# A change to a kernel

A Trainium2 kernel in raw Bass. Each change is traced through the code before it is run; then its result is given, and at the end why.

## The inputs

From the reference program:

~~~python
kernel_name = 'mk_hybrid_d2_jaxref_r8_e9aa1a'
~~~

The reference program's inputs, by name, type and shape:

~~~text
L0_attn_a_x: float32 [8, 512, 128]
L0_attn_a_Wq: float32 [128, 128]
L0_attn_a_bq: float32 [128]
L0_attn_a_Wk: float32 [128, 128]
L0_attn_a_bk: float32 [128]
L0_attn_a_Wv: float32 [128, 128]
L0_attn_a_bv: float32 [128]
L0_attn_a_Wo: float32 [128, 128]
L0_attn_a_bo: float32 [128]
L0_attn_b_W_qkv: float32 [128, 384]
L0_attn_b_u_qkv: float32 [384]
L0_attn_b_sigma_qkv: float32 [1]
L0_attn_b_W_proj: float32 [128, 128]
L0_attn_b_u_proj: float32 [128]
L0_attn_b_sigma_proj: float32 [1]
L0_ffn_Wr: float32 [128, 8]
L0_ffn_W1: float32 [8, 128, 512]
L0_ffn_W2: float32 [8, 512, 128]
L1_attn_a_norm1_w: float32 [128]
L1_attn_a_norm2_w: float32 [128]
L1_attn_a_g_wq: float32 [128, 128]
L1_attn_a_g_kv_down: float32 [128, 32]
L1_attn_a_g_k_up: float32 [32, 32]
L1_attn_a_g_v_up: float32 [32, 32]
L1_attn_a_g_wo: float32 [128, 128]
L1_attn_a_l_wq: float32 [128, 128]
L1_attn_a_l_wk: float32 [128, 32]
L1_attn_a_l_wv: float32 [128, 32]
L1_attn_a_l_wo: float32 [128, 128]
L1_attn_b_Wu: float32 [256, 128]
L1_attn_b_bu: float32 [256]
L1_attn_b_Wv: float32 [256, 128]
L1_attn_b_bv: float32 [256]
L1_attn_b_Wo: float32 [128, 256]
L1_attn_b_bo: float32 [128]
L1_attn_b_zero: float32 [8, 1]
L1_attn_b_pos: float32 [8, 255]
L1_ffn_qweights: int32 [6, 128, 128]
L1_ffn_scales: float32 [6, 128, 8]
L1_ffn_biases: float32 [6, 128]
L1_ffn_lora_a: float32 [6, 32, 128]
L1_ffn_lora_b: float32 [6, 128, 32]
L1_ffn_ln_gamma: float32 [3, 128]
L1_ffn_ln_beta: float32 [3, 128]
~~~

## The kernel

This version passes the check below. Parts that the changes do not touch are left out, as marked.

~~~python
from contextlib import ExitStack
import numpy as np
import concourse.bass as bass
from concourse import mybir
F32 = mybir.dt.float32
BF16 = mybir.dt.bfloat16
FP16 = mybir.dt.float16
I32 = mybir.dt.int32
U32 = mybir.dt.uint32
ALU = mybir.AluOpType
ACT = mybir.ActivationFunctionType
AX = mybir.AxisListType
P = 128
B, S = 8, 512
T = S // P
# ... lines 16 to 26 left out
        self.sem, self.per, self.lead = sem, per, lead
    def at(self, n, c=None):
        c = self.per if c is None else c
        return n * self.per + (self.lead * self.per + c)
# ... lines 31 to 39 left out
    def at(self, n, p, c=None):
        c = self.per if c is None else c
        return n * (self.per // 2) + (self.lead * self.per + c - p * (self.per // 2))
# ... lines 43 to 50 left out
    def sb(self, name, shape, dt):
        return self.ctx.enter_context(self.nc.sbuf_tensor(f"{self.name}_{name}", shape, dt))
    def counter(self, name, per=1, lead=0):
        self.sems.append(self.ctx.enter_context(self.nc.semaphore(f"{self.name}_{name}")))
        s = Signal(self.sems[-1], per, lead)
        if lead:
            self.credits.append(s)
        return s
# ... lines 59 to 61 left out
        for sem in s.sems if lead else []:
# ... lines 63 to 88 left out
def tiles(n):
    return bass.ds(n * T, T)
def keep_awake(pe, k, o, times, start=True):
    for _ in range(times):
        pe.matmul(o, k.nothing, k.onesb.unsqueeze(1).to_broadcast([P, T, P]), start=start, stop=True, skip_group_check=True)
# ... lines 94 to 103 left out
class Norm:
    PER = {"layer": 2, "rms": 4, "layer_rms": 4}
    def __init__(self, st, res, eps, kind, second=None, second_steps=0, keep=None, out=None):
# ... lines 107 to 122 left out
    def stats(self, dve, n, p):
        steps = Steps(dve, self.stats_done, n)
        for j in range(T):
            ins = dve.bn_stats(self.sums[:, p, j, :], self.res[:, bass.ds(n * T + j, 1), :].rearrange("p a b -> p (a b)"))
        steps.did(ins)
        steps.settle()
        for j in range(T):
            ins = dve.bn_aggr(self.mv[:, p, j, :], self.sums[:, p, j, :])
        steps.did(ins)
        steps.end()
# ... lines 133 to 139 left out
        steps = Steps(pool, self.pool_steps, n)
# ... lines 141 to 158 left out
    def first_out(self, n, p, j):
        if self.keep is None:
            return self.out[:, p, j, :]
        return self.keep[:, bass.ds(n * T + j, 1), :].rearrange("p a b -> p (a b)")
    def apply(self, dve, n, p, free, free_at):
# ... lines 164 to 168 left out
        for j in range(T):
            x = self.res[:, bass.ds(n * T + j, 1), :].rearrange("p a b -> p (a b)")
# ... lines 171 to 183 left out
class Feed:
    def __init__(self, st, k, norm, turned_bank):
        self.norm, self.k, self.bank = norm, k, turned_bank
# ... lines 187 to 189 left out
    def vector(self, dve, n, p):
        self.norm.apply(dve, n, p, self.turned, self.turned.at(n - 2))
        self.norm.stats(dve, n + 1, 1 - p)
# ... lines 193 to 199 left out
    def scalar(self, act, n, p, users, users_at):
        if self.norm.out2 is not None:
            self.norm.apply_second(act, n, p, self.turned, self.turned.at(n - 2))
        act.wait_ge(self.turned.sem, self.turned.at(n))
# ... lines 204 to 210 stand in the diff
    def routed(m):
        return 0 <= m < B - 1
    with Stage(nc, "lin") as st:
        bank = [k.ps[:, i, :] for i in range(8)]
        ps_x, ps_q, ps_kv, ps_sum, ps_out = bank[0], bank[1], k.ps[:, 2:4, :], bank[4], bank[7]
# ... lines 216 to 258 left out
        def _(sp):
            derived.load_first(sp)
# ... lines 261 to 266 stand in the diff
                pool.wait_ge(stats_done.sem, stats_done.at(n))
                need(pool, powered, powered.at(n - 1))
# ... lines 269 to 275 left out
            derived.clear_rows(pool)
            pool.memset(minus_half[:, :], -0.5).then_inc(ones_set.sem, 1)
            pool.wait_ge(ones_set.sem, 1)
            derived.rest_rows(pool)
# ... lines 280 to 284 left out
            derived.wait_first(pool)
# ... lines 286 to 288 left out
            for n in range(2, STEP_COUNT):
                scatters = 2 * T if 0 <= n - 4 < route.full else 0
                if scatters:
                    route.number(pool, n - 4)
                for i in range(scatters // 2):
                    route.scatter(pool, n - 4, i)
                if routed(n - 2):
# ... lines 296 to 301 stand in the diff
                act.wait_ge(powered.sem, powered.at(n))
                need(act, x_turned, x_turned.at(n - 2))
                for j in range(T):
                    ins = act.activation(entry[:, n % 2, j, :], k.x[:, n * T + j, :], ACT.Identity, bias=shift[:, n, j:j + 1],
                                         scale=rstd[:, n, j:j + 1])
                ins.then_inc(normed.sem, 1)
# ... lines 308 to 311 left out
            def exponent_q(n):
                act.wait_ge(q_ready.sem, q_ready.at(n))
                need(act, phi, phi.at(n - 1, 2))
                act.activation(eq[:, :], ps_q, ACT.Exp, bias=k.bq).then_inc(eq_ready.sem, 1)
# ... lines 316 to 322 left out
            def copy_quotients(n):
                act.wait_ge(q_turned.sem, q_turned.at(n))
                need(act, out_ready, out_ready.at(n - 2))
                act.activation(aT[:, n % 2, :], ps_sum, ACT.Copy).then_inc(aT_ready.sem, 1)
            derived.split_rows(act)
            apply(0)
            derived.wait_first(act)
            for n in range(STEP_COUNT):
                if n < B:
                    copy_xT(n)
                if routed(n - 3):
                    route.apply(act, n - 3)
                if n < B:
                    exponent_q(n)
                if routed(n - 4):
                    route.exponent(act, n - 4)
# ... lines 339 to 341 left out
                if n + 1 < B:
                    apply(n + 1)
# ... lines 344 to 350 left out
        def _(pe):
# ... lines 352 to 357 left out
            def project(n):
# ... lines 359 to 362 left out
                pe.matmul(ps_q, k.WqT, xT[:, n % 2, :], start=True, stop=True).then_inc(q_ready.sem, 1)
# ... lines 364 to 369 left out
            def sums(n):
# ... lines 371 to 373 left out
                for j in range(T):
                    ins = pe.matmul(ps_sum[:, 0:QUOT], phik[:, n % 2, j, :], vone[:, n % 2, j, :], start=(j == 0), stop=(j == T - 1))
# ... lines 376 to 382 left out
            def output(n):
                pe.wait_ge(divided.sem, divided.at(n))
                for j in range(T):
                    ins = pe.transpose(ps_sum[:, j * P:(j + 1) * P], quot[:, j, :], k.ident)
# ... lines 387 to 393 left out
            derived.wait_first(pe)
            derived.wait_rows(pe)
            pe.wait_ge(ones_set.sem, 3)
            for n in range(STEP_COUNT):
# ... lines 398 to 403 left out
                if routed(n - 4):
                    route.rank(pe, n - 4, ps_x)
# ... lines 406 to 413 left out
                if routed(n - 3):
                    last = min(n, B - 1)
# ... lines 416 to 421 stand in the diff
                derived.wait_x(dve, n)
                need(dve, stats_done, stats_done.at(n - 1))
                for j in range(T):
                    ins = dve.bn_stats(bn[:, j, :], k.x[:, n * T + j, :])
                ins.then_inc(stats_done.sem, 1)
                dve.wait_ge(stats_done.sem, stats_done.at(n, 1))
                for j in range(T):
                    ins = dve.bn_aggr(mv[:, n, j, :], bn[:, j, :])
                ins.then_inc(stats_done.sem, 1)
            def phi_q(n):
                dve.wait_ge(eq_ready.sem, eq_ready.at(n))
                need(dve, phi, phi.at(n - 1))
                dve.tensor_scalar(rq[:, :], ps_q, k.bq, 0.0, ALU.add, ALU.max).then_inc(phi.sem, 1)
# ... lines 435 to 445 left out
            def mask(n):
                dve.wait_ge(sums_ready.sem, sums_ready.at(n))
                need(dve, numden_ready, numden_ready.at(n - 2))
                dve.tensor_tensor(kvbd[:, n % 2, :], ps_sum[:, 0:QUOT], k.headmask2, ALU.mult).then_inc(masked.sem, 1)
# ... lines 450 to 466 left out
            for n in range(4):
                stats(n)
            derived.wait_first(dve)
            for n in range(STEP_COUNT):
                if 0 <= n - 2 < B:
                    add(n - 2)
                if routed(n - 4):
                    route.read_logits(dve, n - 4, ps_q)
                if n in (1, 2):
                    stats(2 * n + 2)
                    stats(2 * n + 3)
# ... lines 478 to 485 left out
                if routed(n - 4):
                    route.gates(dve, n - 4)
                    route.aim(dve, n - 4, ps_x)
# ... lines 489 to 491 left out
                    phi_k(n)
# ... lines 493 to 500 stand in the diff
REGION = REGION_TILES * P
RING = 12
EXACT = 2 * NT
STEPS = EXACT + E - 1
IDLE = STEPS - EXACT
SORTED_ROWS = E * REGION + IDLE * P
# ... lines 507 to 510 left out
class Routing:
    def __init__(self, st, k, depth, idle, full):
        self.st, self.k, self.depth, self.idle, self.full = st, k, depth, idle, full
        self.sure = full * 2 * T - (E - 1)
        self.row = st.sb("row", [P, depth, T, 2, ROW], F32)
# ... lines 516 to 536 left out
        self.fill = st.sb("fill", [P, E + idle, ROW], F32)
# ... lines 538 to 547 left out
        self.steps = st.counter("route_steps", 13)
        self.ranks_ready = st.counter("ranks_ready")
        self.dest_set = st.counter("dest_set")
        self.scattered = [Signal(k.rows_scattered[p], 2 * T * 16, k.batches_scattered[p]) for p in range(depth)]
        for m in range(B):
# ... lines 553 to 558 stand in the diff
    def early_tiles(self, st):
        self.edge_i = st.sb("edge_i", [1, 2, E], I32)
# ... lines 561 to 572 left out
        self.expert_of = st.sb("expert_of", [1, STEPS], I32)
        self.tile_of = st.sb("tile_of", [1, STEPS], I32)
    def rest_tiles(self, st):
        after = STEPS - self.sure
# ... lines 577 to 599 left out
    def stats(self, dve, m):
        if m > 0:
            dve.wait_ge(self.powered.sem, self.powered.at(m - 1))
        for j in range(T):
            ins = dve.bn_stats(self.bn[:, j, :], self.k.x[:, m * T + j, :])
        ins.then_inc(self.stats_done.sem, 1)
        dve.wait_ge(self.stats_done.sem, self.stats_done.at(m, 1))
        for j in range(T):
            ins = dve.bn_aggr(self.mv[:, j, :], self.bn[:, j, :])
        ins.then_inc(self.stats_done.sem, 1)
        dve.wait_ge(self.stats_done.sem, self.stats_done.at(m, 2))
        dve.tensor_scalar(self.tmp[:, :], self.mv[:, :, 1], 1e-5, None, ALU.add)
        dve.tensor_scalar(self.minus_mean[:, :], self.mv[:, :, 0], -1.0, None, ALU.mult).then_inc(self.stats_done.sem, 1)
# ... lines 613 to 619 left out
    def apply(self, act, m):
        act.wait_ge(self.powered.sem, self.powered.at(m))
        self.gone(act, m - self.depth)
        for j in range(T):
            ins = act.activation(self.row[:, m % self.depth, j, 0, 0:P], self.k.x[:, m * T + j, :], ACT.Identity, bias=self.shift[:, j:j + 1],
                                 scale=self.rstd[:, j:j + 1])
        ins.then_inc(self.normed.sem, 1)
# ... lines 627 to 644 left out
    def read_logits(self, dve, m, bank):
        dve.wait_ge(self.logits_ready.sem, self.logits_ready.at(m))
        if m > 0:
            dve.wait_ge(self.steps.sem, self.steps.at(m - 1))
        dve.tensor_copy(self.logit[:, :, :], bank[:, 0:T * E].rearrange("p (j e) -> p j e", j=T)).then_inc(self.steps.sem, 1)
    def choose(self, dve, m):
        self.choose_best(dve, m)
        self.choose_index(dve, m)
        self.choose_hot(dve, m)
    def choose_best(self, dve, m):
        dve.wait_ge(self.steps.sem, self.steps.at(m, self.LOGIT))
        for j in range(T):
            ins = dve.max(self.best[:, j, :], self.logit[:, j, :])
        ins.then_inc(self.steps.sem, 1)
    def choose_index(self, dve, m):
        dve.wait_ge(self.steps.sem, self.steps.at(m, self.BEST))
        for j in range(T):
            ins = dve.max_index(self.index[:, j, :], self.best[:, j, :], self.logit[:, j, :])
        ins.then_inc(self.steps.sem, 1)
        if m > 0:
            dve.wait_ge(self.e2_ready.sem, self.e2_ready.at(m - 1))
        dve.tensor_tensor(self.gap[:, :], self.best[:, :, 1], self.best[:, :, 0], ALU.subtract).then_inc(self.gap_ready.sem, 1)
    def choose_hot(self, dve, m):
        dve.wait_ge(self.steps.sem, self.steps.at(m, self.INDEX))
        dve.tensor_copy(self.indexf[:, :, :], self.index[:, :, 0:2].rearrange("p j s -> p s j")).then_inc(self.steps.sem, 1)
        dve.wait_ge(self.steps.sem, self.steps.at(m, self.NUMBER))
        iota = self.k.iota.unsqueeze(1).unsqueeze(1).to_broadcast([P, 2, T, E])
        dve.tensor_tensor(self.hot[:, :, :, :], iota, self.indexf[:, :, :].unsqueeze(3).to_broadcast([P, 2, T, E]),
                          ALU.is_equal).then_inc(self.steps.sem, 1)
        dve.wait_ge(self.steps.sem, self.steps.at(m, self.HOT))
        if m > 0:
            dve.wait_ge(self.ranks_ready.sem, self.ranks_ready.at(m - 1))
        dve.tensor_tensor(self.taken[:, 0:T, :], self.hot[:, 0, :, :], self.hot[:, 1, :, :], ALU.add).then_inc(self.steps.sem, 1)
    def exponent(self, act, m):
        act.wait_ge(self.gap_ready.sem, self.gap_ready.at(m))
        if m > 0:
            act.wait_ge(self.steps.sem, self.steps.at(m - 1, self.SECOND_GATE))
        act.activation(self.e2[:, :], self.gap[:, :], ACT.Exp).then_inc(self.e2_ready.sem, 1)
    def gates(self, dve, m):
        dve.wait_ge(self.e2_ready.sem, self.e2_ready.at(m))
        dve.tensor_scalar(self.one_plus[:, :], self.e2[:, :], 1.0, None, ALU.add).then_inc(self.steps.sem, 1)
        dve.wait_ge(self.steps.sem, self.steps.at(m, self.ONE_PLUS))
        self.gone(dve, m - self.depth)
        dve.reciprocal(self.row[:, m % self.depth, :, 0, GATE_COL], self.one_plus[:, :]).then_inc(self.steps.sem, 1)
        dve.wait_ge(self.steps.sem, self.steps.at(m, self.FIRST_GATE))
        dve.tensor_tensor(self.row[:, m % self.depth, :, 1, GATE_COL], self.e2[:, :], self.row[:, m % self.depth, :, 0, GATE_COL], ALU.mult).then_inc(self.steps.sem, 1)
    def rank(self, pe, m, bank):
        o = bank[:, 0:(T + 1) * E].rearrange("p (j e) -> p j e", e=E)
        pe.wait_ge(self.steps.sem, self.steps.at(m, self.TAKEN))
        pe.matmul(o, self.k.before, self.taken[:, :, :], start=True, stop=True)
        for d in range(1, T + 1):
            ins = pe.matmul(o[:, d:T + 1, :], self.k.onesb, self.taken[:, 0:T + 1 - d, :], start=False, stop=True, skip_group_check=True)
        ins.then_inc(self.ranks_ready.sem, 1)
    def aim(self, dve, m, bank):
# ... lines 699 to 711 left out
    def number(self, pool, m):
        pool.wait_ge(self.copied.sem, self.copied.at(m))
        pool.tensor_copy(self.row[:, m % self.depth, :, :, DEST_COL].bitcast(U32), self.k.dests[:, m * T:(m + 1) * T, :]).then_inc(self.dest_set.sem, 1)
    def scatter(self, pool, m, i):
        j, s = divmod(i, 2)
        if i == 0:
            pool.wait_ge(self.dest_set.sem, self.dest_set.at(m))
            pool.wait_ge(self.steps.sem, self.steps.at(m, self.TARGET))
        pool.indirect_dma_start(self.k.sorted_rows, bass.IndirectOffsetOnAxis(self.target[:, m % self.depth, s, j:j + 1], 0),
                                self.row[:, m % self.depth, j, s, :], None).then_inc(self.scattered[m % self.depth].sem, 16)
    def early_table(self, dve):
        placed = self.placed[0:1, self.full % 2, :]
        done, sure = self.early_tabled.sem, self.sure
        dve.wait_ge(self.steps.sem, self.steps.at(self.full - 1, self.PLACED))
# ... lines 726 to 753 left out
        dve.tensor_tensor(self.tile_of[:, 0:sure], self.skip_f[:, :], self.k.steps[0:1, 0:sure], ALU.add).then_inc(done, 1)
        dve.wait_ge(done, 15)
    REST_PARTS = 9
    def rest_table(self, dve, part):
        placed = self.placed[0:1, B % 2, :]
        done, sure, after = self.rest_tabled.sem, self.sure, STEPS - self.sure
# ... lines 760 to 791 left out
        if part == 7:
            dve.wait_ge(done, 12)
            dve.tensor_scalar(self.expert_of[:, sure:STEPS], self.late_expert_f[:, :], float(E - 1), None, ALU.min)
            dve.tensor_reduce(self.late_skip_f[:, :], self.late_skipped[:, :, :], AX.X, ALU.add).then_inc(done, 1)
        if part == 8:
            dve.wait_ge(done, 13)
            dve.scalar_tensor_tensor(self.tile_of[:, sure:STEPS], self.late_skip_f[:, :], self.taken_early[0:1, 0:1], self.k.steps[0:1, 0:after],
                                     ALU.add, ALU.add).then_inc(done, 1)
            dve.wait_ge(done, 14)
    def all_early(self, sp):
# ... lines 802 to 807 stand in the diff
                     self.fill[:, E:E + self.idle, :]).then_inc(self.filled.sem, 16)
    def fill_end(self, eng, e):
# ... lines 810 to 812 left out
        at = eng.value_load(self.fill_at[0:1, e:e + 1], min_val=0, max_val=E * REGION - P)
        eng.dma_start(self.k.sorted_rows[bass.ds(at, P), :], self.fill[:, e, :]).then_inc(self.filled.sem, 16)
# ... lines 815 to 824 left out
                     io["W2"][e].rearrange("(c f) h -> f c h", c=C)).then_inc(loaded.sem, 16)
def experts_routed(nc, k, io, name, route, weights, derived=None):
# ... lines 827 to 833 stand in the diff
        ps_route = (bank[0], bank[2])
# ... lines 835 to 842 stand in the diff
        product = st.sb("product", [P, RING, P], F32)
        sent = [Signal(sem, 16, earlier * len(range(u, STEPS, RING))) for u, sem in enumerate(k.products_sent)]
        turned, rT_ready = st.counter("rows_turned"), st.counter("rT_ready")
        W1_ready, hid_ready = st.counter("W1_ready"), st.counter("hid_ready")
        relu_done, out_ready = st.counter("relu_done"), st.counter("out_ready")
# ... lines 848 to 854 stand in the diff
        def all_sent(eng):
            for s in range(STEPS - RING, STEPS):
# ... lines 857 to 867 stand in the diff
                        route.gone(sp, m)
# ... lines 869 to 882 stand in the diff
                    route.number(pool, m)
                route.scatter(pool, m, i)
            def send(s):
                pool.wait_ge(product_ready.sem, product_ready.at(s))
                pool.indirect_dma_start(k.products, bass.IndirectOffsetOnAxis(rows_in[:, s % RING, DEST_COL:DEST_COL + 1].bitcast(U32), 0),
                                        product[:, s % RING, :], None).then_inc(sent[s % RING].sem, 16)
            scatter()
            route.power(pool, LAST)
            for _ in range(AT_ONCE):
# ... lines 892 to 918 stand in the diff
        def _(pe):
            def turn(s):
                full = rows_loaded[s % RING]
                pe.wait_ge(full.sem, full.at(s // RING))
                need(pe, rT_ready, rT_ready.at(s - 2))
                pe.transpose(ps_turn[s % 2][:, 0:P], rows_in[:, s % RING, 0:P], k.ident).then_inc(turned.sem, 1)
# ... lines 925 to 932 left out
            def project(s):
                e = pe.value_load(expert_of[0:1, s:s + 1], min_val=0, max_val=E - 1)
                pe.wait_ge(relu_done.sem, relu_done.at(s))
                need(pe, product_ready, product_ready.at(s - 2))
                for c in range(C):
                    ins = pe.matmul(ps_out[s % 2][:, 0:P], hid[:, s % 2, c * P:(c + 1) * P],
                                    W2[:, bass.ds(e, 1), c * P:(c + 1) * P].rearrange("f a h -> f (a h)"),
                                    start=(c == 0), stop=(c == C - 1))
                ins.then_inc(out_ready.sem, 1)
            def routed_last(pe):
                pe.wait_ge(route.steps.sem, route.steps.at(LAST, route.PLACED))
            pe.wait_ge(loaded.sem, 16 * (E + 1))
# ... lines 945 to 950 stand in the diff
                    turn(s + 2)
                if s + 1 < STEPS:
                    hidden(s + 1)
# ... lines 954 to 967 stand in the diff
                dve.wait_ge(turned.sem, turned.at(s))
                need(dve, hid_ready, hid_ready.at(s - 2))
                dve.tensor_copy(rT[:, s % 2, :], ps_turn[s % 2][:, 0:P]).then_inc(rT_ready.sem, 1)
            def copy_W1(s):
                e = dve.value_load(expert_of[0:1, s:s + 1], min_val=0, max_val=E - 1)
                dve.tensor_copy(W1_now[:, s % 2, :], W1[:, bass.ds(e, 1), :].rearrange("h a f -> h (a f)")).then_inc(W1_ready.sem, 1)
            def weigh(s):
# ... lines 975 to 981 stand in the diff
                    copy_rows(s + 2)
# ... lines 983 to 1003 stand in the diff
        self.widths = [sum(w for _, _, w in seg) for seg in segs]
        self.last = max(i for i, here in enumerate(pieces) if here)
# ... lines 1006 to 1012 left out
LATENT = Plan(6, [[(0, 0, 512)], [(1, 0, 384)], [(2, 0, 256), (3, 256, 128)]], [512, 384, 512],
# ... lines 1014 to 1017 left out
PT = 4 * sum(LATENT.pitches)
# ... lines 1019 to 1027 left out
def grouped_attention(nc, k, io, entries):
# ... lines 1029 to 1033 left out
    with Stage(nc, "grp") as st:
# ... lines 1035 to 1056 left out
        pt = st.sb("pt", [P, 2, PT], F32)
# ... lines 1058 to 1087 left out
        pv_done = st.counter("pv_done", 4)
# ... lines 1089 to 1124 left out
        def _(pool):
# ... lines 1126 to 1185 left out
            def pad_v(m):
                p = m % 2
                pool.wait_ge(qkv_copied.sem, qkv_copied.at(m))
                need(pool, pv_done, pv_done.at(m - 2))
# ... lines 1190 to 1235 left out
        def _(act):
# ... lines 1237 to 1246 left out
            def drain(m, half):
                act.wait_ge(pv_done.sem, pv_done.at(m, 2 * half + 2))
# ... lines 1249 to 1254 left out
            def exponent(m, c):
                at = plan(m)
                s, r = divmod(c, at.per_slot)
                pair, seg = r % 2, r // 2
                w = at.widths[seg]
                if r == 0:
                    need(act, pv_done, pv_done.at(m, s - 1))
                act.wait_ge(scored.sem, chunks_before(m) + c + 1)
                act.activation(at.pair(pt[:, s % 2, :], pair, seg)[:, :, 0:w], ring[(chunks_before(m) + c) % 2][:, :, 0:w],
                               ACT.Exp, scale=scale).then_inc(exp_done.sem, 1)
# ... lines 1265 to 1269 left out
            for m in range(UNITS2):
                for c in range(plan(m).chunks):
                    exponent(m, c)
# ... lines 1273 to 1281 left out
            entries.apply(act, 0, 0)
            act.activation(entries.table[:, :], k.beta[:, 0:1], ACT.Gelu)
            copy_aT(UNITS2 - 1)
            for e in range(1, entries.NORMED_AHEAD):
                entries.apply(act, e, e)
        @block.tensor
        def _(pe):
# ... lines 1289 to 1349 left out
            def values(m, s, i):
# ... lines 1351 to 1363 left out
                if i == at.last:
                    ins.then_inc(pv_done.sem, 1)
# ... lines 1366 to 1425 left out
            keep_awake(pe, k, ring[0][:, 0, :], 4)
            turn_back(UNITS2 - 1)
            keep_awake(pe, k, ring[0][:, 0, :], 3)
            output(UNITS2 - 1)
            keep_awake(pe, k, ring[0][:, 0, :], 6)
        @block.vector
        def _(dve):
# ... lines 1433 to 1439 left out
            def stats(m, halves_added=0):
# ... lines 1441 to 1458 left out
            def apply(m):
                p = m % 2
                dve.wait_ge(powered.sem, powered.at(m, 2))
                src, to = of(k.x, m), of(h, m)
                for j in range(T):
                    ins = dve.tensor_scalar(to[:, j, :], src[:, j, :], mv[:, p, j, 0:1], rstd[:, p, j:j + 1], ALU.subtract, ALU.mult)
                ins.then_inc(normed.sem, 1)
# ... lines 1466 to 1533 left out
            def drain(m, half):
                dve.wait_ge(pv_done.sem, pv_done.at(m, 2 * half + 2))
# ... lines 1536 to 1559 left out
            def early_entry(e):
                dve.wait_ge(added.sem, added.at(B + e))
                entries.stats(dve, e, e)
            stats(0)
            apply(0)
            stats(1)
            add_back(2, 0)
            add_back(2, 1)
            apply(1)
# ... lines 1569 to 1572 left out
            stats(2, halves_added=2)
            low_parts(0)
            stack(0)
            apply(2)
            stats(3)
# ... lines 1578 to 1582 left out
            for m in range(B):
# ... lines 1584 to 1589 left out
                if m > 0:
                    stats(m + 3, halves_added=int(m < B - 3))
# ... lines 1592 to 1604 left out
                if m + 3 < B:
                    apply(m + 3)
                if m == B - 1:
                    stats(m + 4)
                low_parts(m + 2)
            for m in range(B, UNITS2):
# ... lines 1611 to 1615 left out
                if m + 4 < UNITS2:
                    stats(m + 4)
# ... lines 1618 to 1638 left out
def soft_attention(nc, k, io, route, weights):
# ... lines 1640 to 1653 left out
    with Stage(nc, "soft") as st:
# ... lines 1655 to 1665 left out
        pt = k.arena.rearrange("p (s c) -> p s c", s=2)
# ... lines 1667 to 1675 left out
        bank = [k.ps[:, i, :] for i in range(8)]
# ... lines 1677 to 1703 left out
        pv_done = st.counter("pv_done", 4)
# ... lines 1705 to 1758 left out
        def _(sp):
# ... lines 1760 to 1792 left out
                        for s in range(2):
                            read_products(sp, k, s, q)
# ... lines 1795 to 1800 stand in the diff
                pool.wait_ge(stats_done.sem, stats_done.at(m))
                need(pool, powered, powered.at(m - 1))
# ... lines 1803 to 1838 left out
            for n in range(B):
                for c in range(PASS):
# ... lines 1841 to 1843 left out
                    if n > 2 and c < 10 and c % 2 == 0:
                        route.scatter(pool, n - 3, 3 + c // 2)
                    if n > 1 and c == (16 if n + 1 < B else 8):
                        route.number(pool, n - 2)
                    if 1 < n < B - 1 and c in (18, 20, 22):
                        route.scatter(pool, n - 2, (c - 18) // 2)
                    if n == B - 1 and c > 8 and c % 2 == 1:
                        route.scatter(pool, n - 2, (c - 9) // 2)
# ... lines 1852 to 1858 left out
        def _(act):
# ... lines 1860 to 1870 left out
            def copy_v(m):
                act.wait_ge(v_ready.sem, v_ready.at(m))
                act.wait_ge(pads_set.sem, 3)
                need(act, pv_done, pv_done.at(m - 2))
# ... lines 1875 to 1894 left out
            def exponent(n, c):
                s, pair, seg = weights_of(c)
                w = LATENT.widths[seg]
                if c % LATENT.per_slot == 0:
                    need(act, pv_done, pv_done.at(n, s - 1))
                if n == c == 0:
                    act.wait_ge(early_back.sem, early_back.at(EARLY - 1))
                    act.wait_ge(late_back.sem, late_back.at(B - 1 - EARLY))
                act.wait_ge(weighed.sem, weighed.at(n, c + 1))
                act.activation(LATENT.pair(pt[:, s % 2, :], pair, seg)[:, :, 0:w], ring[second_turn(n, c) % RING3][:, :, 0:w],
                               ACT.Exp, scale=scale).then_inc(exp_done.sem, 1)
            def drain(n, half):
                act.wait_ge(pv_done.sem, pv_done.at(n, 2 * half + 2))
# ... lines 1908 to 1930 left out
            for n in range(B):
                for c in range(PASS):
                    exponent(n, c)
# ... lines 1934 to 1939 left out
                    if c == 5 and n > 1:
                        route.exponent(act, n - 2)
# ... lines 1942 to 1961 left out
                    if c == 22 and n > 0:
                        route.apply(act, n - 1)
# ... lines 1964 to 1970 left out
            route.exponent(act, B - 2)
            copy_aT(B - 1)
        @block.tensor
        def _(pe):
# ... lines 1975 to 2055 left out
            def values(n, s, i):
# ... lines 2057 to 2072 left out
                if i == LATENT.last:
                    ins.then_inc(pv_done.sem, 1)
# ... lines 2075 to 2104 left out
            keep_awake(pe, k, bank[0], 24)
# ... lines 2106 to 2108 left out
            keep_awake(pe, k, bank[0], 28)
# ... lines 2110 to 2113 left out
            keep_awake(pe, k, bank[0], 22)
            for d in range(PASS):
# ... lines 2116 to 2119 left out
                if 3 <= d < 15:
                    keep_awake(pe, k, bank[HALF_B], 2)
                if d >= 16:
                    keep_awake(pe, k, bank[HALF_A], 2)
# ... lines 2124 to 2126 left out
            for n in range(B):
                for c in range(PASS):
                    if c == 15 and 1 < n < B - 1:
                        pe.wait_ge(m_copied.sem, m_copied.at(n + 1, 1))
                        route.rank(pe, n - 2, bank[HALF_A])
                    if c == 7 and n == B - 1:
                        pe.wait_ge(drained.sem, drained.at(n - 1))
                        route.rank(pe, n - 2, bank[HALF_A])
# ... lines 2135 to 2173 left out
            keep_awake(pe, k, bank[1], 3)
            turn_sums(B - 1, 1)
            route.rank(pe, B - 2, bank[0])
            keep_awake(pe, k, bank[1], 3)
            turn_back(B - 1)
            keep_awake(pe, k, bank[1], 3)
            output(B - 1)
            keep_awake(pe, k, bank[1], 4)
        @block.vector
        def _(dve):
# ... lines 2184 to 2189 left out
            def stats(m):
# ... lines 2191 to 2204 left out
            def apply(m):
                dve.wait_ge(powered.sem, powered.at(m))
                need(dve, x_turned, x_turned.at(m - 2))
                for j in range(T):
                    ins = dve.tensor_scalar(entry[:, m % 2, j, :], k.x[:, m * T + j, :], mv[:, m % 2, j, 0:1], rstd[:, m % 2, j:j + 1],
                                            ALU.subtract, ALU.mult)
                ins.then_inc(normed.sem, 1)
# ... lines 2212 to 2250 left out
            stats(0)
            apply(0)
# ... lines 2253 to 2255 left out
            stats(1)
            apply(1)
            add_back(2)
            stats(2)
            rest_part(1, 0)
            rest_part(1, 1)
            apply(2)
            for d in range(PASS):
                maximum(0, d)
                if d == 20:
                    stats(3)
                if d == 13:
                    split_maxima(0, 0)
            for n in range(B):
                for c in range(PASS):
                    if n > 1 and c == 2:
                        route.read_logits(dve, n - 2, bank[HALF_B])
# ... lines 2273 to 2307 left out
            route.read_logits(dve, B - 2, bank[HALF_B])
            route.choose(dve, B - 2)
            divide(B - 1, 1)
            route.gates(dve, B - 2)
            route.aim(dve, B - 2, bank[0])
            add(B - 1)
class Entries:
    DEPTH, AHEAD, NORMED_AHEAD = 4, 4, 3
    def __init__(self, st, k):
        self.st, self.k = st, k
# ... lines 2318 to 2329 left out
    def stats(self, dve, e, b):
        if e > 0:
            dve.wait_ge(self.stats_done.sem, self.stats_done.at(e - 1))
        for j in range(T):
            ins = dve.bn_stats(self.bn[:, j, :], self.k.x[:, b * T + j, :])
        ins.then_inc(self.stats_done.sem, 1)
        dve.wait_ge(self.stats_done.sem, self.stats_done.at(e, 1))
        if e >= self.DEPTH:
            dve.wait_ge(self.powered.sem, self.powered.at(e - self.DEPTH))
        for j in range(T):
            ins = dve.bn_aggr(self.mv[:, e % self.DEPTH, j, :], self.bn[:, j, :])
        ins.then_inc(self.stats_done.sem, 1)
# ... lines 2342 to 2357 left out
    def apply(self, act, e, b):
        i = e % self.DEPTH
        act.wait_ge(self.powered.sem, self.powered.at(e))
        for j in range(T):
            ins = act.activation(self.rows[:, i, j, :], self.k.x[:, b * T + j, :], ACT.Identity, bias=self.shift[:, i, j:j + 1],
                                 scale=self.rstd[:, i, j:j + 1])
        ins.then_inc(self.normed.sem, 1)
def tail(nc, k, out, entries):
# ... lines 2366 to 2401 left out
    with Stage(nc, "tail") as st:
        bank = [k.ps[:, i, :] for i in range(8)]
# ... lines 2404 to 2436 left out
        stats = st.counter("unit_stats", 2)
# ... lines 2438 to 2463 left out
        def _(pool):
# ... lines 2465 to 2468 left out
            def unit_power(i):
                pool.wait_ge(stats.sem, stats.at(i))
# ... lines 2471 to 2519 left out
        def _(act):
            def apply(e, b):
                if e >= entries.DEPTH:
                    act.wait_ge(bank_set.sem, use["in", in_order[e - entries.DEPTH]])
                entries.apply(act, e, b)
# ... lines 2525 to 2556 left out
            for t in range(FIRST, END):
# ... lines 2558 to 2565 left out
                if t + 3 in enters and entry_no[enters[t + 3]] >= entries.NORMED_AHEAD:
                    apply(entry_no[enters[t + 3]], enters[t + 3][1])
# ... lines 2568 to 2574 left out
        def _(pe):
# ... lines 2576 to 2633 left out
            for t in range(FIRST, END):
# ... lines 2635 to 2641 left out
                if unit_at(t + 1):
                    if t < 3:
                        keep_awake(pe, k, ps_uv[0], 3)
# ... lines 2645 to 2660 left out
        def _(dve):
            counts = [0] * FEAT
            def entry_stats(e, f, b):
                if f == 1:
                    dve.wait_ge(bank_read.sem, use["mixed", b])
                entries.stats(dve, e, b)
            def unit_stats(i):
                dve.wait_ge(first_ready.sem, first_ready.at(i))
                need(dve, stats, stats.at(i - 1))
                for j in range(T):
                    ins = dve.bn_stats(sums[:, j, :], ps_y[i % Y][:, j * P:(j + 1) * P])
                ins.then_inc(stats.sem, 1)
                dve.wait_ge(stats.sem, stats.at(i, 1))
# ... lines 2674 to 2676 left out
                ins.then_inc(stats.sem, 1)
# ... lines 2678 to 2746 left out
for _name, _width in [("ident", P), ("WqT", P), ("WkvT", 2 * P), ("WoT", P), ("bq", 1), ("headmask2", P + H), ("Wr", E),
                      ("region", E), ("region_tiles", E), ("not_after", E * E), ("steps", STEPS), ("iota", E),
# ... lines 2749 to 2764 left out
def setup(nc, k, ctx, io):
    def sb(name, shape, dt):
        return ctx.enter_context(nc.sbuf_tensor(name, shape, dt))
    k.x = sb("x", [P, NT, P], F32)
    k.ps = ctx.enter_context(nc.psum_tensor("ps", [P, 8, 512], F32))
# ... lines 2770 to 2775 left out
    k.before = sb("before", [P, P], BF16)[:, :]
    k.expert_layers = 0
    k.rows_scattered = [ctx.enter_context(nc.semaphore(f"rows_scattered{p}")) for p in range(3)]
# ... lines 2779 to 2784 stand in the diff
    k.products = nc.dram_tensor("products", [PRODUCT_ROWS, P], F32, kind="Internal").ap()
    k.Wqkv_s = sb("Wqkv_s", [P, 3 * P], F32)
# ... lines 2787 to 2824 left out
    k.steps = w["steps"]
# ... lines 2826 to 2836 left out
class Derived:
# ... lines 2838 to 2879 left out
        self.steps = st.counter("derived_steps", 16)
# ... lines 2881 to 2922 left out
    def pool_at(self, pool, s):
        if s == 16:
            pool.wait_ge(self.half_set.sem, 1)
            pool.wait_ge(self.steps.sem, 5)
            pool.tensor_tensor(self.rv[:, :], self.vn[:, :], self.minus_half[:, :], ALU.pow).then_inc(self.rooted.sem, 1)
        if s == 22:
            pool.wait_ge(self.steps.sem, 9)
            pool.tensor_tensor(self.rw[:, :], self.ss[:, :], self.minus_half[:, :], ALU.pow).then_inc(self.rooted.sem, 1)
    def scalar_at(self, act, s):
        a = self.ATTENTION
        if s == 33:
            act.wait_ge(self.row_steps.sem, 3)
            act.activation(self.k.rows[0:1, a:ROW_W], self.row[:, a:ROW_W], ACT.Copy).then_inc(self.late_parts.sem, 1)
        if s == 35:
            act.wait_ge(self.row_steps.sem, 4)
            act.activation(self.part[:, a:ROW_W], self.rest[:, 0, a:ROW_W], ACT.Copy).then_inc(self.late_parts.sem, 1)
            act.activation(self.k.rows[32:33, a:ROW_W], self.rest[:, 0, a:ROW_W], ACT.Copy)
        if s == 37:
            act.wait_ge(self.row_steps.sem, 5)
            act.activation(self.k.rows[64:65, a:ROW_W], self.rest[:, 1, a:ROW_W], ACT.Copy).then_inc(self.late_parts.sem, 1)
# ... lines 2943 to 2982 left out
    def vector_at(self, dve, s):
        k, o, steps, products = self.k, self.narrow, self.steps.sem, self.products.sem
# ... lines 2985 to 3068 left out
def hybrid_kernel(nc, io, out, stages=None):
    todo = STAGES if stages is None else stages
    k = Kept()
    with ExitStack() as ctx:
# ... lines 3073 to 3075 left out
        with Stage(nc, "route1") as st:
# ... lines 3077 to 3082 left out
            derived = Derived(st, k, io)
            linear_attention(nc, k, io, route, weights, derived)
            experts_routed(nc, k, io, "moe1", route, weights, derived)
# ... lines 3086 to 3099 left out
def laid_out(i):
# ... lines 3101 to 3133 left out
    packs = {
# ... lines 3135 to 3150 left out
        "not_after": same(np.tril(np.ones((E, E), np.float32))), "steps": same(np.arange(STEPS, dtype=np.float32)),
# ... lines 3152 to 3180 left out
def kernel(**inputs):
# ... lines 3182 to 3187 left out
    for name, a in laid_out(inputs).items():
        a = _np.ascontiguousarray(a)
        arrays[f"in_{name}"] = a
        io[name] = nc.dram_tensor(f"in_{name}", a.shape, _mybir.dt.from_np(a.dtype), kind="ExternalInput").ap()
# ... lines 3192 to 3195 left out
~~~

## The check

Each version is built for the chip and then run in the instruction-level simulator with its race detector on. The run must end, and the outputs must be finite and agree with the reference within bounds. A version can fail by a data race, a semaphore race, a deadlock, NaN or inf, wrong values, a read of memory that it has not written, or a refusal by the build. The simulator fills memory that was never written with NaN and refuses most reads of bytes that still belong to an earlier tile.

## Change 1, to the kernel above

~~~diff
--- before.py
+++ after.py
@@ -204,7 +204,7 @@
         act.wait_ge(users.sem, users_at)
         act.activation(self.xT[:, p, :], self.bank, ACT.Copy).then_inc(self.xT_ready.sem, 1)
 def linear_attention(nc, k, io, route, weights, derived):
-    STEP_COUNT = B + 3
+    STEP_COUNT = B + 2
     def need(eng, signal, value):
         if value > 0:
             eng.wait_ge(signal.sem, value)
@@ -261,6 +261,7 @@
             load_weights(sp, io, weights.W1, weights.W2, weights.loaded)
             derived.load_rest(sp)
             route.fill_idle(sp)
+            route.fetch_ahead(sp)
         @block.gpsimd
         def _(pool):
             def power(n):
@@ -296,6 +297,9 @@
                     route.power(pool, n - 2)
                 for i in range(scatters // 2, scatters):
                     route.scatter(pool, n - 4, i)
+            route.number(pool, route.full)
+            for i in range(route.scattered_ahead):
+                route.scatter(pool, route.full, i)
         @block.scalar
         def _(act):
             def apply(n):
@@ -416,6 +420,7 @@
                     pe.wait_ge(eq_ready.sem, eq_ready.at(last))
                     pe.wait_ge(phi.sem, phi.at(last, 1))
                     route.gate(pe, n - 3, ps_q)
+            keep_awake(pe, k, ps_sum, 6)
         @block.vector
         def _(dve):
             def stats(n):
@@ -493,8 +498,9 @@
                 if routed(n - 2):
                     dve.wait_ge(added.sem, added.at(n - 2))
                     route.stats(dve, n - 2)
-                if n == route.full + 4:
+                if n == route.full + 3:
                     route.early_table(dve)
+            route.read_logits(dve, B - 2, ps_q)
 ROW = P + 2
 GATE_COL, DEST_COL = P, P + 1
 REGION_TILES = NT + 1
@@ -553,6 +559,9 @@
             k.batches_scattered[m % depth] += 1
         self.ends_set = st.counter("ends_set")
         self.filled = st.counter("filled", 16)
+        self.rows_in = k.rows_in
+        self.rows_loaded = [st.counter(f"rows_loaded{u}", 16) for u in range(RING)]
+        self.scattered_ahead = T if full < B - 2 else 0
         self.early_tabled = st.counter("early_table_steps", self.EARLY_STEPS)
         self.rest_tabled = st.counter("rest_table_steps", self.REST_STEPS)
     EARLY_STEPS, REST_STEPS = 15, 14
@@ -802,6 +811,15 @@
         for m in range(self.full - self.depth, self.full):
             self.gone(sp, m)
         sp.wait_ge(self.early_tabled.sem, self.EARLY_STEPS)
+    FETCHED_AHEAD = 4
+    def fetch(self, sp, s):
+        at = sp.value_load(self.tile_of[0:1, s:s + 1], min_val=0, max_val=SORTED_ROWS // P - 1)
+        tile = self.k.sorted_rows.rearrange("(t p) f -> t p f", p=P)[bass.ds(at, 1)].rearrange("a p f -> (a p) f")
+        sp.dma_start(self.rows_in[:, s % RING, :], tile).then_inc(self.rows_loaded[s % RING].sem, 16)
+    def fetch_ahead(self, sp):
+        self.all_early(sp)
+        for s in range(self.FETCHED_AHEAD):
+            self.fetch(sp, s)
     def fill_idle(self, sp):
         sp.wait_ge(self.set_up.sem, 5)
         sp.dma_start(self.k.sorted_rows[E * REGION:SORTED_ROWS, :].rearrange("(t p) f -> p t f", p=P),
@@ -827,7 +845,9 @@
     earlier, k.expert_layers = k.expert_layers, k.expert_layers + 1
     FULL, SURE = route.full, route.sure
     LAST = B - 1
-    AT_ONCE = 4
+    BATCH6 = FULL < LAST - 1
+    AT_ONCE = 3 if BATCH6 else 4
+    CHOSEN = 6 if BATCH6 else 4
     with Stage(nc, name) as st:
         bank = [k.ps[:, i, :] for i in range(8)]
         ps_turn, ps_hid, ps_out = bank[3:5], bank[5:7], (bank[7], bank[1])
@@ -835,8 +855,7 @@
         W1, W2, loaded = weights.W1, weights.W2, weights.loaded
         route.rest_tiles(st)
         expert_of, tile_of = route.expert_of, route.tile_of
-        rows_in = st.sb("rows_in", [P, RING, ROW], F32)
-        rows_loaded = [st.counter(f"rows_loaded{u}", 16) for u in range(RING)]
+        rows_in, rows_loaded = route.rows_in, route.rows_loaded
         rT = st.sb("rT", [P, 2, P], F32)
         W1_now = st.sb("W1_now", [P, 2, F], F32)
         hid = st.sb("hid", [P, 2, F], F32)
@@ -848,7 +867,6 @@
         product_ready = st.counter("product_ready")
         st.sems += route.st.sems
         block = st.block(drain_pool=False)
-        sorted_tiles = k.sorted_rows.rearrange("(t p) f -> t p f", p=P)
         def need(eng, signal, value):
             if value > 0:
                 eng.wait_ge(signal.sem, value)
@@ -857,11 +875,7 @@
                 eng.wait_ge(sent[s % RING].sem, sent[s % RING].at(s // RING))
         @block.sync
         def _(sp):
-            def fetch(s):
-                at = sp.value_load(tile_of[0:1, s:s + 1], min_val=0, max_val=SORTED_ROWS // P - 1)
-                sp.dma_start(rows_in[:, s % RING, :], sorted_tiles[bass.ds(at, 1)].rearrange("a p f -> (a p) f")).then_inc(rows_loaded[s % RING].sem, 16)
-            route.all_early(sp)
-            for s in range(STEPS):
+            for s in range(route.FETCHED_AHEAD, STEPS):
                 if s == SURE:
                     route.all_filled(sp)
                     for m in range(B - route.depth, B):
@@ -869,14 +883,18 @@
                     sp.wait_ge(route.rest_tabled.sem, route.REST_STEPS)
                 if s >= RING:
                     sp.wait_ge(sent[s % RING].sem, sent[s % RING].at(s // RING - 1))
-                fetch(s)
+                route.fetch(sp, s)
                 if 20 <= s < 20 + E:
                     route.fill_end(sp, s - 20)
             all_sent(sp)
             read_products(sp, k, 0, 0)
         @block.gpsimd
         def _(pool):
-            waiting = [(m, i) for m in range(FULL, B) for i in range(2 * T)]
+            waiting = [(m, i) for m in range(FULL, B) for i in range(2 * T)][route.scattered_ahead:]
+            def may_scatter(s):
+                if BATCH6:
+                    return s % 3 != 1 and s > 4
+                return s % 3 == 2 and (waiting[0][0] < LAST or s > 10)
             def scatter():
                 m, i = waiting.pop(0)
                 if i == 0:
@@ -892,27 +910,30 @@
                 scatter()
             for s in range(STEPS):
                 send(s)
-                if s % 3 != 1 and waiting and (waiting[0][0] < LAST or s > 10):
+                if waiting and may_scatter(s):
                     scatter()
                 if derived:
-                    derived.pool_at(pool, s)
+                    derived.pool_at(pool, s - 3)
         @block.scalar
         def _(act):
             def relu(s):
                 act.wait_ge(hid_ready.sem, hid_ready.at(s))
                 need(act, out_ready, out_ready.at(s - 2))
                 act.activation(hid[:, s % 2, :], ps_hid[s % 2], ACT.Relu).then_inc(relu_done.sem, 1)
-            route.apply(act, LAST)
             for s in range(STEPS):
                 relu(s)
                 if s == 0:
+                    route.apply(act, LAST)
+                if s == 1:
                     route.repeat(act, LAST)
-                if s == 1:
+                if s == 2:
                     route.copy_xT(act, LAST, ps_route[0])
-                if s == 6:
+                if s == 2 and BATCH6:
+                    route.exponent(act, LAST - 1)
+                if s == CHOSEN + 3:
                     route.exponent(act, LAST)
                 if derived:
-                    derived.scalar_at(act, s)
+                    derived.scalar_at(act, s - 3)
             all_sent(act)
             read_products(act, k, 1, 0)
         @block.tensor
@@ -945,6 +966,7 @@
             pe.wait_ge(route.early_tabled.sem, route.EARLY_STEPS)
             turn(0)
             turn(1)
+            keep_awake(pe, k, bank[7], 4)
             hidden(0)
             for s in range(STEPS):
                 if s + 2 < STEPS:
@@ -954,14 +976,18 @@
                 if s == SURE:
                     pe.wait_ge(route.rest_tabled.sem, route.REST_STEPS)
                 project(s)
-                if s == 0:
+                if s == 1:
                     route.turn(pe, LAST, ps_route[0])
-                if s == 2:
+                if s == 2 and BATCH6:
+                    route.rank(pe, LAST - 1, ps_route[1])
+                if s == (5 if BATCH6 else 3):
+                    if BATCH6:
+                        pe.wait_ge(route.steps.sem, route.steps.at(LAST - 1))
                     route.gate(pe, LAST, ps_route[1])
-                if s == 6:
+                if s == CHOSEN + 3:
                     route.rank(pe, LAST, ps_route[0])
                 if derived:
-                    derived.tensor_at(pe, s, routed_last)
+                    derived.tensor_at(pe, s - 3, routed_last)
         @block.vector
         def _(dve):
             def copy_rows(s):
@@ -975,7 +1001,6 @@
                 dve.wait_ge(out_ready.sem, out_ready.at(s))
                 dve.tensor_scalar(product[:, s % RING, :], ps_out[s % 2][:, 0:P], rows_in[:, s % RING, GATE_COL:GATE_COL + 1], None,
                                   ALU.mult).then_inc(product_ready.sem, 1)
-            route.stats(dve, LAST)
             dve.wait_ge(loaded.sem, 16 * (E + 1))
             for s in range(-2, STEPS):
                 if s + 2 < STEPS:
@@ -983,21 +1008,32 @@
                     copy_W1(s + 2)
                 if s >= 0:
                     weigh(s)
-                if s == 3:
+                if s == -1:
+                    route.stats(dve, LAST)
+                if BATCH6:
+                    if s == 0:
+                        route.choose_best(dve, LAST - 1)
+                        route.choose_index(dve, LAST - 1)
+                    if s == 1:
+                        route.choose_hot(dve, LAST - 1)
+                    if s == 3:
+                        route.gates(dve, LAST - 1)
+                    if s == 4:
+                        route.aim(dve, LAST - 1, ps_route[1])
+                if s == CHOSEN:
                     route.read_logits(dve, LAST, ps_route[1])
                     route.choose_best(dve, LAST)
-                if s == 4:
+                if s == CHOSEN + 1:
                     route.choose_index(dve, LAST)
-                if s == 5:
+                if s == CHOSEN + 2:
                     route.choose_hot(dve, LAST)
-                if s == 8:
+                if s == CHOSEN + 5:
                     route.gates(dve, LAST)
-                if s == 9:
                     route.aim(dve, LAST, ps_route[0])
-                if 11 <= s < 11 + route.REST_PARTS:
-                    route.rest_table(dve, s - 11)
+                if CHOSEN + 7 <= s < CHOSEN + 7 + route.REST_PARTS:
+                    route.rest_table(dve, s - CHOSEN - 7)
                 if derived:
-                    derived.vector_at(dve, s)
+                    derived.vector_at(dve, s - 3)
 class Plan:
     def __init__(self, per_slot, segs, pitches, pieces):
         self.per_slot, self.chunks, self.segs, self.pitches, self.pieces = per_slot, 4 * per_slot, segs, pitches, pieces
@@ -1795,6 +1831,8 @@
             sp.wait_ge(weighed.sem, weighed.at(B - 2))
             sp.wait_ge(m_rows[1].sem, m_rows[1].at(B - 1))
             load_weights(sp, io, weights.W1, weights.W2, weights.loaded)
+            sp.wait_ge(pv_done.sem, pv_done.at(B - 1))
+            route.fetch_ahead(sp)
         @block.gpsimd
         def _(pool):
             def power(m):
@@ -2779,6 +2817,7 @@
     k.batches_scattered = [0, 0, 0]
     k.came_back = [ctx.enter_context(nc.semaphore(f"came_back{q}")) for q in range(len(BACK))]
     k.arena = sb("arena", [P, 2 * PT], F32)[:, :]
+    k.rows_in = k.arena[:, 2 * PT - RING * ROW:2 * PT].rearrange("p (u f) -> p u f", u=RING)
     k.back = k.arena[:, 0:2 * NT * P].rearrange("p (s t f) -> p s t f", s=2, t=NT)
     k.products_sent = [ctx.enter_context(nc.semaphore(f"products_sent{u}")) for u in range(RING)]
     k.sorted_rows = nc.dram_tensor("sorted_rows", [SORTED_ROWS, ROW], F32, kind="Internal").ap()
~~~

### Trace

1. Hunks in order.
- Linear stage: `STEP_COUNT` goes from 11 to 10. SP adds `fetch_ahead`. Pool adds `number`/`scatter` of batch `full`. PE adds 6 dummy matmuls on `ps_sum` (bank 4). `early_table` moves to n = full+3. DVE adds a last `read_logits(6)` from bank 1.
- Routing: takes over `rows_in` and the 12 `rows_loaded` semaphores, adds `scattered_ahead`, `fetch` and `fetch_ahead`.
- Expert stage: adds `BATCH6` and `CHOSEN`, and changes `AT_ONCE` from 4 to 3 if `BATCH6` else 4. SP starts at s=4. Pool has a new scatter schedule. The routing work for batch 7 moves, work for batch 6 is added in banks 2 and 0, and the derived work runs 3 steps later. PE adds 4 dummy matmuls on bank 7.
- Soft stage: SP waits on `pv_done`, then runs `fetch_ahead`.
- Setup: `k.rows_in` becomes the top of `k.arena`.

2. Does `STEP_COUNT` = 10 drop any work? n runs 0..9. `add(n-2)` reaches batch 7 at n=9. `routed(n-2)` covers stats and power of batch 6 at n=8. `routed(n-3)` covers apply and gate of 6 at n=9. `routed(n-4)` reaches only 5, so the choice for batch 6 is missing here. The new `read_logits(B - 2)` takes its first step, and the rest must come in the expert stage. The line that passes `full` is left out. The branch `BATCH6 = FULL < LAST - 1` fits full=5 for the linear route and 6 for soft, whose scatter lines end with batch 5. With full=5, `n == route.full + 3` is n=8.

3. Is `early_table` at n=8 too early? It waits for `steps.at(4, PLACED)`. `route.aim(dve, n - 4, ...)` for batch 4 is issued earlier in the same iteration. It reads `placed[5 % 2]`, and its last line waits for `done` 15 before `aim(5)`. Closed as far as printed; its inner lines are left out.

4. `read_logits(6)` waits for `logits_ready.at(6)` (PE gate at n=9) and `steps.at(5)` (aim of 5, n=9, earlier on DVE). PE rank(5) waits only for TAKEN(5), so there is no cycle.

5. Can `keep_awake(pe, k, ps_sum, 6)` meet a reader of bank 4? ACT `copy_quotients(7)` reads it. PE at n=9 waits in `rank(5)` for TAKEN(5). DVE issues that after `add(7)`, which stands first at n=9 and needs the output product of aT(7), hence `aT_ready`. The wait lines in `output` are left out, but add cannot be right without them. Bank 4 is free. The first writer of `k.nothing` is left out.

6. Pool's early scatters: `number(5)` waits for `copied.at(5)`, from ACT at n=8, and scatter (5,0) waits for TARGET(5), from DVE at n=9. SP's `all_early` waits for batches below 5. Batch 5 raises the same semaphore as batch 5-depth, but `apply(5)` on ACT first waited in `gone(5 - depth)`. So batch 5's increments cannot fill the older count, and the Trainium skill's warning about two DMAs in flight on one semaphore is answered.

7. Does `rows_in` overlap a live range? The pitches give 512+384+512 = 1408, so PT = 5632 and the arena is 11264 words. `rows_in` takes 12*130 = 1560 words, 9704..11263. `k.back` ends at 2*32*128 = 8192. These are disjoint, so `read_products` is safe.

8. In soft, `pt` slot 1 covers 5632..11263 and does overlap `rows_in`. The fetch follows `sp.wait_ge(pv_done.sem, pv_done.at(B - 1))`, value 32, four per batch. That is the last PE read of `pt`, and each was preceded by the ACT write it consumes. Closed. In the other direction, soft's first exponents overwrite moe1's rows only after `all_sent` and the stage end. Whether the linear stage or Derived views the arena is in left-out lines.

9. Fetches: slots 0..3 each use their own semaphore, value 16. SP then starts at s=4 and first reuses a slot at s=12 under the `sent` wait. SP itself waited for `early_tabled` in the earlier block. The rows fetched are among the `sure` tiles, for which batches below full suffice. `PE turn` still waits for `rows_loaded`.

10. Start of the expert stage. DVE s=-1 issues `stats(7)`. Pool issues scatter (5,4), which has no `number`, then power(7), then three scatters: 4+4 finish batch 5 before `send(0)`. ACT after relu(0) waits for powered(7), and for `gone(5)` or `gone(4)` by depth; both complete without any send. No cycle.

11. Batch 6, by hand:
- DVE s=0: best and index, giving gap. DVE s=1: hot, giving TAKEN(6).
- PE s=2 ranks into bank 2 after project(2); DVE s=1 needs out_ready(1) and turned(3), both issued earlier.
- ACT s=2 does copy_xT(7), whose turn PE issued at s=1, then exponent(6), whose gap came at DVE s=0.
- DVE s=3 gates, s=4 aim, which needs out_ready(4).
- PE s=5 waits for `steps.at(LAST - 1)`, reached at DVE s=4, then gates batch 7 into bank 2. The bank has been read by then.

12. Batch 7: DVE s=6 reads the logits, s=7 index, s=8 TAKEN. PE s=9 ranks into bank 0, whose copy_xT reader preceded the gate. ACT s=9 exponent, DVE s=11 gates and aim. In soft (CHOSEN=4) the same chain is PE 3, DVE 4, 5, 6, PE and ACT 7, DVE 9. Each wait is on an earlier step.

13. Pool schedule with BATCH6: batch 6 at s=5,6,8,9,11,12,14,15, after TARGET(6) at DVE s=4. Batch 7 at s=17,18,20,21,23,24,26,27, after s=11. SP needs all of it at SURE: 40-(E-1), which is 33 if E is 8. There SP has only needed send(20) or so, and pool can go on to s=27 because rows through 32 are fetched. Soft: 5 before the loop, batch 6 at 2,5,8, batch 7 at 11..32, against SURE 41. `rest_table` ends at s=21 or 19, before the first late entry.

14. Derived shift: old aim at 9 becomes 11, rank 6 becomes 9, gate 2 becomes 5, while derived moves by 3. A PE wait in `routed_last` that was safe after aim at 9 now comes at 12 or later, with aim at 11. Arguments become as low as -5 on DVE and -3 elsewhere; the printed bodies test `s ==`. The latest printed ones are 37 on ACT; PE and DVE bodies are left out, and the last argument is STEPS-4.

15. Bank 7 dummies precede project(0), which starts with `start=(c == 0)` and overwrites; PE completes matmuls in order. No DVE reader is live.

16. Nothing printed fails. The riskiest new access is the DMA into `rows_in` over soft's `pt`, closed by the wait for `pv_done.at(B - 1)`. The residual risks are Derived's unprinted steps and any unprinted use of the arena. The forecast is a pass.

Verdict before the run: it passes the check (chance of passing: 82 in 100).

### Result

The version passed the check.

## Why change 1 passed

A near version failed with a data race:

~~~text
RaceCondition: Single-core race (core 0)
WRITE(arena) without proper synchronization with prior op READ(arena) which is PE instruction #3381, but this WRITE is only synchronized with PE instructions through #3367. The current op is SDMA packets on HWDGE queue of SP (qSPDynamicHW) engines 0,1,2,3,4,5,6,7,8,9,10,11,12,13,14,15 (#340 on engine 0).
Prior Instruction I-13773 :  PE Matmult out=[dt.float32@ps_set+134912:[[4096, 32], [1, 256]]] in=[dt.float32@arena_set+9728:[[11264, 128], [1, 256]], dt.float32@soft_vpad_set+3744:[[4096, 128], [1, 32]]] start_tensor_calc=False stop_tensor_calc=True tile_size=(128, 32) tile_position=(0, 32) 
[cut]
~~~

From that version to this one:

~~~diff
--- before.py
+++ after.py
@@ -1832,4 +1832,5 @@
             sp.wait_ge(m_rows[1].sem, m_rows[1].at(B - 1))
             load_weights(sp, io, weights.W1, weights.W2, weights.loaded)
+            sp.wait_ge(pv_done.sem, pv_done.at(B - 1))
             route.fetch_ahead(sp)
         @block.gpsimd
~~~

The riskiest edit is `k.rows_in = k.arena[:, 2 * PT - RING * ROW:2 * PT]`. The arena has 11264 words per partition, as the message's `[11264, 128]` confirms, and `RING * ROW` is 12*130 = 1560, so `rows_in` covers words 9704 to 11263. The soft stage's `pt` is the same arena. Its slot 1 covers words 5632 to 11263 and is still read by PE when the SP queue comes to `route.fetch_ahead(sp)`.

In the near version SP's printed waits before that call, `weighed.at(B - 2)` and `m_rows[1].at(B - 1)`, did not cover the last value matmuls. The message shows an SP DMA write synchronized with PE only through #3367, against PE #3381 reading `arena_set+9728`, 256 words. Those words, 9728 to 9983, lie in the first three `rows_in` slots.

The added `sp.wait_ge(pv_done.sem, pv_done.at(B - 1))` waits for 7*4+4 = 32. With `counter("pv_done", 4)`, that is the increment on the last slot's `LATENT.last` matmul. The Trainium skill's TensorE page says matmuls complete in program order, so all earlier reads of `pt` are over too. The ordering rule is the checker's, given by its message. The semaphore values come from the code.

The trace in hindsight. The forecast was right. Step 8 decided it: it found the overlap with `pt` slot 1 and the `pv_done` wait of 32 that closes it, which is the line that separates the near version. Step 7's arena size of 11264 words agrees with the message. One detail of step 1 is false: the printed work for batch 6 in the expert stage, `rank` and `aim`, uses only `ps_route[1]`, which is bank 2, as step 11 has it; bank 0, `ps_route[0]`, serves batch 7. The slip does not touch the verdict. Step 14 rested on left-out PE and DVE bodies of `Derived`, step 3 on the unprinted part of `early_table`, step 5 on unprinted waits in `output`, and step 2 took `full` as 5 or 6 by fit. The pass settles in the simulator the doubts about Derived's shifted steps and about other users of the arena. Runs on a chip: not run.

To carry over. When a prefetch is moved into an earlier stage and its buffer becomes part of a shared arena, work out the word range it overlaps, and check that the issuing queue waits for the last reader of those words, not only for waits kept for other loads.
